# A change to a kernel

A Trainium2 kernel in raw Bass. Each change is traced through the code before it is run; then its result is given, and at the end why.

## The inputs

The reference program's inputs, by name, type and shape:

~~~text
x: float32 [128, 64, 128]
ctx_1024: float32 [128, 64, 128]
_lenS2: int32 [128]
mask_BxS_bf1: bool [128, 64]
L0_attn_WQ: float32 [128, 128]
L0_attn_bQ: float32 [128]
L0_attn_WK: float32 [128, 128]
L0_attn_bK: float32 [128]
L0_attn_WV: float32 [128, 128]
L0_attn_bV: float32 [128]
L0_attn_WO: float32 [8, 128]
L0_attn_bO: float32 [128]
L0_xattn_Wq: float32 [128, 128]
L0_xattn_bq: float32 [128]
L0_xattn_Wk: float32 [128, 128]
L0_xattn_bk: float32 [128]
L0_xattn_Wv: float32 [128, 128]
L0_xattn_bv: float32 [128]
L0_xattn_Wo: float32 [128, 128]
L0_xattn_bo: float32 [128]
L0_ffn_w1: float32 [512, 128]
L0_ffn_conv_w: float32 [512, 1, 3]
L0_ffn_conv_b: float32 [512]
L0_ffn_w2: float32 [128, 512]
L1_attn_Wq: float32 [128, 128]
L1_attn_bq: float32 [128]
L1_attn_Wk: float32 [128, 128]
L1_attn_bk: float32 [128]
L1_attn_Wv: float32 [128, 128]
L1_attn_bv: float32 [128]
L1_attn_Wo: float32 [128, 128]
L1_attn_bo: float32 [128]
L1_attn_gamma: float32 [128]
L1_attn_beta: float32 [128]
L1_xattn_Wq: float32 [128, 128]
L1_xattn_bq: float32 [128]
L1_xattn_Wk: float32 [128, 128]
L1_xattn_bk: float32 [128]
L1_xattn_Wv: float32 [128, 128]
L1_xattn_bv: float32 [128]
L1_xattn_Wf: float32 [128, 128]
L1_xattn_bf: float32 [128]
L1_ffn_router_w: float32 [8, 128]
L1_ffn_gate_proj: float32 [8, 128, 352]
L1_ffn_up_proj: float32 [8, 128, 352]
L1_ffn_down_proj: float32 [8, 352, 128]
L2_attn_ln1_w: float32 [4, 128]
L2_attn_tm_mix_k: float32 [4, 1, 1, 128]
L2_attn_tm_mix_v: float32 [4, 1, 1, 128]
L2_attn_tm_mix_r: float32 [4, 1, 1, 128]
L2_attn_tm_k_w: float32 [4, 128, 128]
L2_attn_tm_v_w: float32 [4, 128, 128]
L2_attn_tm_r_w: float32 [4, 128, 128]
L2_attn_tm_o_w: float32 [4, 128, 128]
L2_attn_time_decay: float32 [4, 128]
L2_attn_time_first: float32 [4, 128]
L2_attn_ln2_w: float32 [4, 128]
L2_attn_cm_mix_k: float32 [4, 1, 1, 128]
L2_attn_cm_mix_r: float32 [4, 1, 1, 128]
L2_attn_cm_k_w: float32 [4, 512, 128]
L2_attn_cm_v_w: float32 [4, 128, 512]
L2_attn_cm_r_w: float32 [4, 128, 128]
L2_attn_lnf_w: float32 [128]
L2_xattn_W: float32 [128, 128]
L2_xattn_b: float32 [128]
L2_ffn_Wg: float32 [128, 8]
L2_ffn_bg: float32 [8]
L2_ffn_W1: float32 [8, 128, 512]
L2_ffn_b1: float32 [8, 512]
L2_ffn_W2: float32 [8, 512, 128]
L2_ffn_b2: float32 [8, 128]
L3_attn_Wq: float32 [128, 128]
L3_attn_bq: float32 [128]
L3_attn_Wk: float32 [128, 128]
L3_attn_bk: float32 [128]
L3_attn_Wv: float32 [128, 128]
L3_attn_bv: float32 [128]
L3_attn_rel_emb: float32 [16, 511]
L3_xattn_Wq1: float32 [128, 512]
L3_xattn_Wk1: float32 [128, 512]
L3_xattn_Wv1: float32 [128, 512]
L3_xattn_Wk2: float32 [128, 512]
L3_xattn_Wv2: float32 [128, 512]
L3_xattn_Wo: float32 [512, 128]
L3_xattn_bo: float32 [128]
L3_ffn_slot_query: float32 [1, 16, 128]
L3_ffn_d_Wq: float32 [128, 128]
L3_ffn_d_Wk: float32 [128, 128]
L3_ffn_d_Wv: float32 [128, 128]
L3_ffn_d_Wo: float32 [128, 128]
L3_ffn_d_bq: float32 [128]
L3_ffn_d_bk: float32 [128]
L3_ffn_d_bv: float32 [128]
L3_ffn_d_bo: float32 [128]
L3_ffn_c_Wq: float32 [128, 128]
L3_ffn_c_Wk: float32 [128, 128]
L3_ffn_c_Wv: float32 [128, 128]
L3_ffn_c_Wo: float32 [128, 128]
L3_ffn_c_bq: float32 [128]
L3_ffn_c_bk: float32 [128]
L3_ffn_c_bv: float32 [128]
L3_ffn_c_bo: float32 [128]
L3_ffn_e_ln_g: float32 [16, 128]
L3_ffn_e_ln_b: float32 [16, 128]
L3_ffn_e_W1: float32 [16, 128, 512]
L3_ffn_e_b1: float32 [16, 512]
L3_ffn_e_Wg: float32 [16, 128, 512]
L3_ffn_e_bg: float32 [16, 512]
L3_ffn_e_W2: float32 [16, 512, 128]
L3_ffn_e_b2: float32 [16, 128]
~~~

## The kernel

This version passes the check below. Parts that the changes do not touch are left out, as marked.

~~~python
from contextlib import ExitStack
import numpy as np
import concourse.bass as bass
from concourse import mybir
F32 = mybir.dt.float32
U8 = mybir.dt.uint8
I32 = mybir.dt.int32
ALU = mybir.AluOpType
ACT = mybir.ActivationFunctionType
AX = mybir.AxisListType.X
P = 128
B, S = 128, 64
T = B * S
# ... lines 14 to 17 left out
class Scope:
# ... lines 19 to 24 left out
    def sb(self, name, shape, dt=F32):
        return self.ctx.enter_context(self.nc.sbuf_tensor(f"{self.name}_{name}", shape, dt))
    def sbs(self, name, shape, dt=F32):
        return [self.sb(f"{name}{u}", shape, dt) for u in range(self.flights)]
    def psum(self, name):
        return [self.ctx.enter_context(self.nc.psum_tensor(f"{self.name}_{name}{u}", [P, 8 // self.flights, BANK],
                                                           F32)) for u in range(self.flights)]
    def sem(self, name):
        self.semaphores.append(self.nc.alloc_semaphore(f"{self.name}_{name}"))
        return self.semaphores[-1]
# ... lines 35 to 48 left out
    def __init__(self, s, name, width, k, mean, var, eps, after=None):
# ... lines 50 to 95 left out
    for _, _, step, at in sorted(steps, key=lambda s: s[:2]):
# ... lines 97 to 106 left out
def staggered(turns, period, *steps):
    for _, j, m in sorted((m * period + place, j, m) for j, (place, _) in enumerate(steps) for m in range(turns)):
        steps[j][1](m)
def interleaved(*groups):
    order = sorted((start + (m - first) * period + place, g, j, m) for g, (first, turns, start, period, steps) in enumerate(groups)
                   for j, (place, _) in enumerate(steps) for m in range(first, first + turns))
    for _, g, j, m in order:
        groups[g][4][j][1](m)
# ... lines 115 to 142 left out
def mha(nc, k, name, cross, w, col, scale, at, out_mult=1.0, has_wo=True, add_q=False, bias=None,
        rowmask=None, centred=True, arriving=None, early=None, ahead=(), in_place=False):
    CT = 256
    NB, NT = CT // S, T // CT
    with ExitStack() as ctx:
# ... lines 148 to 162 left out
        ps = ctx.enter_context(nc.psum_tensor(f"{name}_ps", [P, 8, BANK], F32))
        loaded, bias_loaded, zeroed, w_steps, weights, bk_ready, bo_mm, bo_ready = (s.sem(x) for x in (
            "loaded", "bias_loaded", "zeroed", "w_steps", "weights", "bk_ready", "bo_mm", "bo_ready"))
# ... lines 166 to 172 left out
        block = ctx.enter_context(nc.Block())
        xres, cols = k["x"], k["cols"]
        src = k["ctx"] if cross else xres
        PERIOD, place = at
# ... lines 177 to 272 left out
        def _(pe):
# ... lines 274 to 289 left out
            def values(t):
# ... lines 291 to 444 left out
                    dve.tensor_tensor(wx[:], W[3][:], k["center"][:], ALU.add).then_inc(weights, 1)
# ... lines 446 to 517 left out
def wide_mha(nc, k, name, cross, w, col, scale, at, out_mult=1.0, has_wo=True, add_q=False, bias=None,
        rowmask=None, centred=True, arriving=None, early=None, ahead=(), by_dve=()):
    CT = 256
    NB, NT = CT // S, T // CT
    with ExitStack() as ctx:
# ... lines 523 to 537 left out
        ps = ctx.enter_context(nc.psum_tensor(f"{name}_ps", [P, 8, BANK], F32))
        loaded, bias_loaded, zeroed, w_steps, weights, bk_ready, bo_mm, bo_ready = (s.sem(x) for x in (
            "loaded", "bias_loaded", "zeroed", "w_steps", "weights", "bk_ready", "bo_mm", "bo_ready"))
# ... lines 541 to 548 left out
        block = ctx.enter_context(nc.Block())
        xres, cols = k["x"], k["cols"]
        src = k["ctx"] if cross else xres
        PERIOD, place = at
# ... lines 553 to 806 left out
                    dve.tensor_tensor(wx[:], W[3][:], k["center"][:], ALU.add).then_inc(weights, 1)
# ... lines 808 to 871 left out
def quantised_ffn(nc, k, early):
    CT, NS, HT = 512, 4, 4
    NT, CLOSE_AFTER = T // CT, 5
    with ExitStack() as ctx:
# ... lines 876 to 886 left out
        ps = ctx.enter_context(nc.psum_tensor("L0_ffn_ps", [P, 8, BANK], F32))
        round_set, w_abs, w_total, w_steps, w_ready = (s.sem(x) for x in (
            "round_set", "w_abs", "w_total", "w_steps", "w_ready"))
# ... lines 890 to 895 left out
        block = ctx.enter_context(nc.Block())
        xres, ident = k["x"], k["ident"]
# ... lines 898 to 915 left out
        def _(pool):
            def hidden_back(half):
                def step(t):
                    u = t % 2
                    pool.wait_ge(aq_half[half], t + 1)
                    for j in (2 * half, 2 * half + 1):
                        m = pool.tensor_scalar(aq[u][:, j, :], aq[u][:, j, :], ROUND, qinv[u][:, 1, j:j + 1],
                                               ALU.subtract, ALU.mult)
                    m.then_inc(aq_ready[half], 1)
                return step
            staggered(NT, 14.4, (33.5, hidden_back(0)), (35.7, hidden_back(1)))
        @block.tensor
        def _(pe):
# ... lines 929 to 980 left out
            def contract(t):
                pe.wait_ge(aT_ready[0], t + 1)
                pe.wait_ge(aT_ready[1], t + 1)
                if t >= 1:
                    pe.wait_ge(var_ready, t)
                if t >= CLOSE_AFTER + 1:
                    pe.wait_ge(closed, t - CLOSE_AFTER)
                for a in range(HT):
                    m = pe.matmul(ps[:, 7, :], w2[:, a, :], aT[t % 2][:, a, :], start=(a == 0), stop=(a == HT - 1))
                m.then_inc(y_mm, 1)
# ... lines 991 to 1010 left out
        def _(act):
# ... lines 1012 to 1018 left out
            def quantise_tokens(t):
# ... lines 1020 to 1023 left out
                for j in range(NS):
                    m = act.activation(xq[u][:, j, :], ps[:, 6, j * P:(j + 1) * P], ACT.Identity, bias=half_round[:],
                                       scale=qs[u][:, 0, j:j + 1])
# ... lines 1027 to 1173 left out
def linear_attention(nc, k, early, col):
    CT, NS = 512, 4
    NB, NT = CT // S, T // CT
    with ExitStack() as ctx:
# ... lines 1178 to 1183 left out
        kv, at = s.sbs("kv", [P, 2, NS, P]), s.sbs("at", [P, CT])
        ra, sa, h, rb, sb = (s.sbs(n, [P, CT]) for n in ("ra", "sa", "h", "rb", "sb"))
        ps = ctx.enter_context(nc.psum_tensor("L1_attn_ps", [P, 8, BANK], F32))
        w_steps, w_ready, c_mm, c_ready = (s.sem(n) for n in ("w_steps", "w_ready", "c_mm", "c_ready"))
# ... lines 1188 to 1195 left out
        block = ctx.enter_context(nc.Block())
        xres, ident, cols = k["x"], k["ident"], k["cols"]
# ... lines 1198 to 1202 left out
        def _(pool):
            def scale_keys(t):
                pool.wait_ge(ks_ready, t + 1)
                pool.tensor_tensor(fk[t % 2][:], fk[t % 2][:], ks[t % 2][:], ALU.mult).then_inc(k_ready, 1)
            staggered(NT, 10.5, (0.0, scale_keys))
        @block.tensor
        def _(pe):
# ... lines 1210 to 1212 left out
            def keys(t):
# ... lines 1214 to 1220 left out
            def values(t):
# ... lines 1222 to 1340 left out
            dve.tensor_scalar(turned[:], k["center"][:], cc("gamma"), None, ALU.mult).then_inc(w_ready, 1)
# ... lines 1342 to 1404 left out
def routed_experts(nc, k, d, name, early, ahead=()):
    gated = name == "L1_ffn"
    NE, NT, RING = 8, T // P, 8
    SLOTS = 2 * NT + NE
    TURNS = SLOTS // RING
    F = d[name + "_up"].shape[2]
    FT = -(-F // P)
    rows = [min(P, F - P * a) for a in range(FT)]
    UP = 2 * F if gated else F
    CT, NQ, QT = 4 * P, T // (4 * P), 4
    xrows = nc.dram_tensor(name + "_xrows", (T, P), F32, kind="Internal").ap()
    yrows = nc.dram_tensor(name + "_yrows", ((2 * NT + SLOTS) * P, P), F32, kind="Internal").ap()
    with ExitStack() as ctx:
# ... lines 1418 to 1424 left out
        iota, ticket, before, total_of, resets, dump, rank = (
# ... lines 1426 to 1449 left out
        ps = s.psum("ps")
# ... lines 1451 to 1462 left out
        half_sum, weighed, mixed, xc_mm, sq_ready, var_mm, ln_ready, rs_ready, closed = (s.sem(x) for x in (
            "half_sum", "weighed", "mixed", "xc_mm", "sq_ready", "var_mm", "ln_ready", "rs_ready", "closed"))
        block = ctx.enter_context(nc.Block())
        xres, ident = k["x"], k["ident"]
# ... lines 1467 to 1495 left out
        def _(pool):
            pool.wait_ge(table, 2)
            for v in range(4):
                pool.wait_ge(row_stored[v], 16 * len(parts3[v::4]))
            def gather(t):
                if t >= RING:
                    pool.wait_ge(x_mm, t - RING + 1)
                pool.indirect_dma_start(xg[t % RING][:], None, xrows,
                                        bass.IndirectOffsetOnAxis(ap=take[:, t:t + 1], axis=0)) \
                    .then_inc(gathered[t % RING], 16)
            def scatter(t):
                pool.wait_ge(y_ready, t + 2)
                pool.indirect_dma_start(yrows, bass.IndirectOffsetOnAxis(ap=put[:, t:t + 1], axis=0),
                                        yo[t % RING][:], None).then_inc(scattered[t % RING], 16)
            staggered(SLOTS, 1, (0, gather), (8.5, scatter))
        @block.tensor
        def _(pe):
# ... lines 1513 to 1520 left out
            for c, hot in enumerate((hot1, hot2)):
                pe.wait_ge(hot_ready, c + 1)
                flat = hot[:].rearrange("p e j -> p (e j)")
# ... lines 1524 to 1533 left out
            def tokens(t):
                pe.wait_ge(gathered[t % RING], 16 * (t // RING + 1))
                pe.wait_ge(xT_ready, t + 1)
                pe.transpose(ps[0][:, 3, 0:P], xg[t % RING][:], ident[:]).then_inc(x_mm, 1)
# ... lines 1538 to 1551 left out
            def contract(t):
                u = t % 2
                at = pe.value_load(bias_at[0:1, t:t + 1], min_val=0, max_val=(NE - 1) * P)
                if t == 0:
                    pe.wait_ge(centered, 1)
                pe.wait_ge(mT_ready[u], t // 2 + 1)
                pe.wait_ge(y_ready, t + 1)
                for a in range(FT):
                    g = pe.matmul(ps[1][:, 3, 0:P], mT[u][0:rows[a], a * P:(a + 1) * P],
                                  down[a][:, bass.ds(at, P)], start=(a == 0), stop=(a == FT - 1))
                g.then_inc(y_mm, 1)
# ... lines 1563 to 1668 left out
        def _(dve):
# ... lines 1670 to 1805 left out
            def mix(q):
# ... lines 1807 to 1818 left out
                z.then_inc(mixed, 1)
            def close(q):
                dve.wait_ge(rs_ready, q + 1)
                dve.tensor_tensor(xres[:, q * CT:(q + 1) * CT], ps[q // 2 % 2][:, q % 2, :], rs[q % 3], ALU.mult) \
                    .then_inc(closed, 1)
            staggered(NQ, 2.7, (0, mix), (8.0, close))
def rwkv(nc, k, d, ahead=()):
    NL, CT = 4, 512
    NT, NB, S1, FT = T // CT, CT // S, S + 1, 4
    TURNS, PERIOD = NL * NT, 17.9
    END, END_PERIOD = TURNS * PERIOD + -1.0, 7.184657726639579
    LOW, GAP, RANGE = -1e38, 40.0, -40.0
    with ExitStack() as ctx:
# ... lines 1832 to 1838 stand in the diff
                                  s.sb("cold", [P, NL, 2]))
        rate, decay = s.sb("rate", [P, NL]), s.sb("decay", [P, NL, NB, S])
        wo_mean, lnf, endw = s.sb("wo_mean", [P, NL]), s.sb("lnf", [P, 1]), s.sb("endw", [P, P])
        sqa, rsa, sqb, rsb = (s.sb(x, [P, CT]) for x in ("sqa", "rsa", "sqb", "rsb"))
# ... lines 1843 to 1853 stand in the diff
        ab_arg, ab_ready, g_raw, g_arg, g_ready, bv_ready, den_ready, num_ready, gv_ready, top, low, low_r = (
            s.sem(x) for x in ("ab_arg", "ab_ready", "g_raw", "g_arg", "g_ready", "bv_ready", "den_ready", "num_ready",
# ... lines 1856 to 1872 stand in the diff
            return t.rearrange("p b t -> p (b t)")
        @block.sync
        def _(sp):
            wkvro, cols = d["L2_attn_wkvro"], d["L2_attn_col"]
            sp.dma_start(col[:], cols.rearrange("l p j -> p l j")).then_inc(col_loaded, 16)
            sp.dma_start(lnf[:], d["L2_attn_lnf"]).then_inc(col_loaded, 16)
# ... lines 1879 to 1885 stand in the diff
            for stage in ahead:
# ... lines 1887 to 1896 stand in the diff
                    pe.wait_ge(ln1, m)
                pe.matmul(ps[:, 0, :], avg[:], sqa[:], start=True, stop=True).then_inc(var1_mm, 1)
            def mixed_in(bank, j, l):
                pe.matmul(ps[:, bank, :], now[:, 3 * l + j, :], hp1[:, :, 1:S1], start=True, stop=False)
                return pe.matmul(ps[:, bank, :], old[:, 3 * l + j, :], hp1[:, :, 0:S], start=False, stop=True)
            def keys(m):
                pe.wait_ge(h1, m + 1)
                if m % NT == 0:
                    pe.wait_ge(ready, m // NT + 1)
                    pe.wait_ge(w_loaded[m // NT], 16 * LOADS)
# ... lines 1907 to 1910 left out
            def values(m):
                pe.wait_ge(h1, m + 1)
# ... lines 1913 to 1916 left out
            def receptance(m):
                pe.wait_ge(rmixed, m + 1)
                if m:
                    pe.wait_ge(rc, m)
                pe.matmul(ps[:, 4, :], now[:, 3 * at(m)[0] + 2, :], rmix[:], start=True, stop=True).then_inc(r_mm, 1)
            def output(m):
                pe.wait_ge(wkv, m + 1)
                if m:
                    pe.wait_ge(ln2, m)
                pe.matmul(ps[:, 1, :], wo[:, at(m)[0], :], gv[:], start=True, stop=True).then_inc(o_mm, 1)
            def variance2(m):
                pe.wait_ge(sq2, m + 1)
                pe.matmul(ps[:, 1, :], avg[:], sqb[:], start=True, stop=True).then_inc(var2_mm, 1)
            def hidden(m, half):
                pe.wait_ge(mixed, m + 1)
                if half:
                    pe.wait_ge(relu, 2 * m + 1)
                elif m:
                    pe.wait_ge(xc3, m)
                for a in (2 * half, 2 * half + 1):
                    r = pe.matmul(ps[:, 5 + a % 2, :], wck[:, at(m)[0], a * P:(a + 1) * P], mix[:], start=True, stop=True)
# ... lines 1938 to 1950 stand in the diff
                    r = pe.matmul(ps[:, 7, :], wcv[:, at(m)[0], a, :], rl[:, a, :], start=(a == 0), stop=(a == FT - 1))
                r.then_inc(vv_mm, 1)
            def centred(m):
                pe.wait_ge(z, m + 1)
                pe.matmul(ps[:, 5, :], center[:], er2[:], start=True, stop=True).then_inc(z_mm, 1)
            def end_sum(m):
                e = m - TURNS
                bank = 2 + e % 2
                pe.wait_ge(h1, m + 1)
                if e == 0:
                    pe.wait_ge(ab_arg, TURNS)
                    pe.wait_ge(g_raw, TURNS)
                elif e == 1:
                    pe.wait_ge(bv_ready, TURNS)
                    pe.wait_ge(gv_ready, TURNS)
                else:
                    pe.wait_ge(eclosed, e - 1)
                pe.matmul(ps[:, bank, :], center[:], xres[:, e * CT:(e + 1) * CT], start=True, stop=False)
                pe.matmul(ps[:, bank, :], endw[:], hp1[:, :, 1:S1], start=False, stop=True).then_inc(er_mm, 1)
            def end_variance2(m):
                e = m - TURNS
                pe.wait_ge(esq2, e + 1)
                if e:
                    pe.wait_ge(eln2, e)
# ... lines 1975 to 1982 stand in the diff
                            (70.8, lambda m: contract(m, 1)), (76.1, centred))),
                        (TURNS, NT, END, END_PERIOD, ((3.2, variance1), (16.2, end_sum), (21.2, end_variance2))))
        @block.scalar
        def _(act):
# ... lines 1987 to 2003 stand in the diff
                    act.wait_ge(h1, m)
                act.activation(rsa[:], ps[:, 0, :], ACT.Ln, bias=eps).then_inc(ln1, 1)
                act.wait_ge(ln1, m + 1)
                act.activation(rsa[:], rsa[:], ACT.Exp, scale=-0.5).then_inc(rs1, 1)
            def half_mixed_r(m):
                l = at(m)[0]
                act.wait_ge(h1, m + 1)
                if m % NT == 0:
                    act.wait_ge(ready, m // NT + 1)
                if m:
                    act.wait_ge(r_mm, m)
                act.activation(flat(rmix[:]), hp1[:, :, 1:S1], ACT.Identity, scale=tnow[:, l, 2:3]).then_inc(half_rmix, 1)
            def exp_r(m):
                act.wait_ge(rc, m + 1)
                act.activation(er[:], er[:], ACT.Exp, scale=-1.0).then_inc(er_exp, 1)
            def ln_r(m):
                act.wait_ge(er_exp, m + 1)
                act.activation(er[:], er[:], ACT.Ln, bias=1.0).then_inc(er_ready, 1)
            def exp_ab(m):
# ... lines 2023 to 2025 left out
            def exp_g(m):
                act.wait_ge(g_arg, m + 1)
                act.activation(ex[:, 0, :, 1:S], ex[:, 0, :, 1:S], ACT.Exp).then_inc(g_ready, 1)
            def ln_denominator(m):
                act.wait_ge(low, m + 1)
                if m:
                    act.wait_ge(wkv, m)
                act.activation(tokens(dl[:]), dn[:], ACT.Ln).then_inc(ln_low, 1)
            def reciprocal(m):
                act.wait_ge(low_r, m + 1)
                act.activation(tokens(dl[:]), tokens(dl[:]), ACT.Exp, scale=-1.0).then_inc(rec, 1)
            def square2(m):
                act.wait_ge(xc2, m + 1)
                if m:
                    act.wait_ge(var2_mm, m)
                act.activation(sqb[:], xw[:, at(m)[1]], ACT.Square).then_inc(sq2, 1)
            def rstd2(m):
                act.wait_ge(var2_mm, m + 1)
                if m:
                    act.wait_ge(h2, m)
                act.activation(rsb[:], ps[:, 1, :], ACT.Ln, bias=eps).then_inc(ln2, 1)
                act.wait_ge(ln2, m + 1)
                act.activation(rsb[:], rsb[:], ACT.Exp, scale=-0.5).then_inc(rs2, 1)
            def half_mixed(m):
                l = at(m)[0]
                act.wait_ge(h2, m + 1)
# ... lines 2052 to 2065 stand in the diff
            def ln_rr(m):
                act.wait_ge(er2_exp, m + 1)
                act.activation(er2[:], er2[:], ACT.Ln, bias=1.0).then_inc(er2_ln, 1)
            def sigmoid_rr(m):
                act.wait_ge(er2_ln, m + 1)
                act.activation(er2[:], er2[:], ACT.Exp, scale=-1.0).then_inc(er2_ready, 1)
            def end_square2(m):
                e = m - TURNS
# ... lines 2074 to 2076 left out
                else:
                    act.wait_ge(r_mm, TURNS)
                act.activation(rmix[:], ps[:, 2 + e % 2, :], ACT.Square).then_inc(esq2, 1)
            def end_rstd2(m):
                e = m - TURNS
                act.wait_ge(evar2, e + 1)
                if e:
                    act.wait_ge(eclosed, e)
                else:
                    act.wait_ge(ab_arg, TURNS)
                    act.wait_ge(g_raw, TURNS)
# ... lines 2088 to 2102 stand in the diff
                dve.memset(t[:, :, 0:1], 0.0)
            for j, first_token in enumerate((1.0, 0.0, 1.0)):
                dve.memset(ex[:, j, :, 0:1], first_token)
            dve.memset(flat(dn[:])[:, :, 0:1], 1.0)
            dve.memset(decay[:], 0.0).then_inc(w_steps, 1)
            steps = [1]
            def then(instruction):
                steps[0] += 1
# ... lines 2111 to 2115 left out
            dve.wait_ge(rate_exp, 1)
            dve.wait_ge(col_loaded, 32)
            then(dve.tensor_scalar(rate[:], rate[:], -1.0, None, ALU.mult))
            then(dve.tensor_tensor(tnow[:], col[:, :, 1:4], each(col[:, :, 0:1], [P, NL, 3]), ALU.mult))
            then(dve.tensor_tensor(told[:], each(col[:, :, 0:1], [P, NL, 3]), tnow[:], ALU.subtract))
            then(dve.tensor_tensor(cnow[:], col[:, :, 7:9], each(col[:, :, 6:7], [P, NL, 2]), ALU.mult))
            then(dve.tensor_tensor(cold[:], each(col[:, :, 6:7], [P, NL, 2]), cnow[:], ALU.subtract))
            then(dve.tensor_scalar(endw[:], center[:], lnf[:, 0:1], None, ALU.mult))
            for l in range(NL):
                then(dve.tensor_scalar(decay[:, l, :, :], decay[:, l, :, :], rate[:, l:l + 1], None, ALU.add))
            then(dve.memset(decay[:, :, :, 0:1].rearrange("p l b o -> p (l b) o"), LOW))
            def prepare(l):
                dve.wait_ge(w_loaded[l], 16 * LOADS)
# ... lines 2129 to 2136 stand in the diff
                dve.sem_inc(ready, 1)
            prepare(0)
            def normal1(m):
                dve.wait_ge(rs1, m + 1)
                if m > TURNS:
                    dve.wait_ge(er_mm, m - TURNS)
                elif m:
# ... lines 2144 to 2150 stand in the diff
                dve.scalar_tensor_tensor(flat(rmix[:]), hp1[:, :, 0:S], told[:, l, 2:3], flat(rmix[:]), ALU.mult, ALU.add) \
                    .then_inc(rmixed, 1)
            def clamp_r(m):
                dve.wait_ge(r_mm, m + 1)
                if m:
                    dve.wait_ge(low_r, m)
                dve.tensor_scalar(er[:], ps[:, 4, :], RANGE, None, ALU.max).then_inc(rc, 1)
            def running_max(m):
# ... lines 2159 to 2162 left out
                dve.tensor_tensor_scan(tokens(mm[:]), tokens(decay[:, at(m)[0], :, :]), ps[:, 2, :], LOW, ALU.add, ALU.max) \
                    .then_inc(mx, 1)
            def exponents_ab(m):
                l = at(m)[0]
                dve.wait_ge(mx, m + 1)
                if m:
                    dve.wait_ge(num_ready, m)
                    dve.wait_ge(den_ready, m)
                dve.scalar_tensor_tensor(ex[:, 1, :, 1:S], mm[:, :, 0:S - 1], rate[:, l:l + 1], mm[:, :, 1:S], ALU.add, ALU.subtract)
                dve.tensor_tensor(ex[:, 2, :, 1:S], flat(ps[:, 2, :])[:, :, 1:S], mm[:, :, 1:S], ALU.subtract).then_inc(ab_arg, 1)
            def exponent_g(m):
# ... lines 2174 to 2180 left out
            def clamp_g(m):
                dve.wait_ge(g_raw, m + 1)
                dve.tensor_scalar(ex[:, 0, :, 1:S], ex[:, 0, :, 1:S], GAP, None, ALU.min).then_inc(g_arg, 1)
            def weighted(m):
# ... lines 2185 to 2189 left out
            def scan_den(m):
                dve.wait_ge(ab_ready, m + 1)
                if m:
                    dve.wait_ge(low, m)
                dve.tensor_tensor_scan(tokens(den[:]), tokens(ex[:, 1, :, :]), tokens(ex[:, 2, :, :]), 0.0, ALU.mult, ALU.add) \
                    .then_inc(den_ready, 1)
            def scan_num(m):
                dve.wait_ge(bv_ready, m + 1)
                if m:
                    dve.wait_ge(top, m)
                dve.tensor_tensor_scan(tokens(num[:]), tokens(ex[:, 1, :, :]), tokens(bv[:]), 0.0, ALU.mult, ALU.add) \
                    .then_inc(num_ready, 1)
            def bonus(m):
                dve.wait_ge(g_ready, m + 1)
                dve.wait_ge(v_mm, m + 1)
                if m:
                    dve.wait_ge(o_mm, m)
                dve.tensor_tensor(flat(gv[:]), ex[:, 0, :, :], flat(ps[:, 3, :]), ALU.mult).then_inc(gv_ready, 1)
            def numerator(m):
# ... lines 2209 to 2241 stand in the diff
                    dve.wait_ge(z_mm, m)
                dve.tensor_scalar(er2[:], ps[:, 7, :], -40.0, None, ALU.max).then_inc(rrc, 1)
            def gated(m):
                dve.wait_ge(er2_ready, m + 1)
                dve.wait_ge(vv_mm, 2 * m + 2)
                dve.tensor_tensor(er2[:], er2[:], ps[:, 7, :], ALU.mult).then_inc(z, 1)
            def residual2(m):
                dve.wait_ge(z_mm, m + 1)
                dve.tensor_tensor(xw[:, at(m)[1]], xw[:, at(m)[1]], ps[:, 5, :], ALU.add).then_inc(xc3, 1)
            def end_close(m):
                e = m - TURNS
                dve.wait_ge(ers2, e + 1)
                dve.wait_ge(er_mm, e + 1)
                dve.tensor_tensor(xres[:, e * CT:(e + 1) * CT], ps[:, 2 + e % 2, :], tokens(mm[:]), ALU.mult).then_inc(eclosed, 1)
# ... lines 2256 to 2263 stand in the diff
def padded_attention(nc, k, d, col, early, ahead):
    CT = 512
    NB, NP, NT, RING = CT // S, CT // P, T // CT, 4
    SCALE = float(P) ** -0.5
    with ExitStack() as ctx:
        s = Scope(nc, ctx, "L2_xattn")
        W, w_mean, bo = early.tile["w"], s.sb("w_mean", [P, 1]), s.sb("bo", [P, 1])
        length, lengthf = early.tile["length"], s.sb("lengthf", [P, S])
        iota_q, iota_k = early.tile["iota_q"], early.tile["iota_k"]
        qm = s.sb("qm", [P, S])
        masks, E, PT = s.sbs("masks", [P, NP, S]), s.sbs("E", [P, NP, S]), s.sbs("PT", [P, 2, P])
        ct = [s.sb(f"ct{v}", [P, 2, 2, P]) for v in range(RING)]
        mx, z, rz = s.sbs("mx", [P, NP]), s.sbs("z", [P, NP]), s.sbs("rz", [P, NP])
        at, sq, rs = s.sbs("at", [P, CT]), s.sbs("sq", [P, CT]), s.sbs("rs", [P, CT])
        ps = ctx.enter_context(nc.psum_tensor("L2_xattn_ps", [P, 8, BANK], F32))
        w_steps, weights, b_mm, b_ready, mask_steps = (s.sem(x) for x in (
            "w_steps", "weights", "b_mm", "b_ready", "mask_steps"))
# ... lines 2281 to 2287 left out
        block = ctx.enter_context(nc.Block())
        xres, cres, ident, cols = k["x"], k["ctx"], k["ident"], k["cols"]
        tokens = d["ctx_tokens"]
# ... lines 2291 to 2293 left out
        def _(sp):
            for stage in ahead:
                stage.load(sp)
            for t in range(NT):
                if t >= RING:
                    sp.wait_ge(o_mm, t - RING + 1)
                for j in range(2):
                    for half in range(2):
                        b = t * NB + 4 * j + 2 * half
                        sp.dma_start(ct[t % RING][64 * half:64 * half + 64, j, :, :],
                                     tokens[b:b + 2].rearrange("b k f -> k b f")).then_inc(ct_loaded[t % RING], 16)
        @block.gpsimd
        def _(pool):
            def weigh(t):
                u = t % 2
                pool.wait_ge(rz_ready, t + 1)
                pool.tensor_tensor(E[u][:], E[u][:], rz[u][:].rearrange("p (a o) -> p a o", o=1).to_broadcast([P, NP, S]),
                                   ALU.mult).then_inc(p_ready, 1)
            staggered(NT, 4.4, (9.7, weigh))
# ... lines 2313 to 2454 left out
def joint_attention(nc, k, early, col):
    CT, NB, HP, DJ = 256, 4, 4, 64
    INNER = 2 * HP * DJ
    NT = T // CT
    with ExitStack() as ctx:
        s = Scope(nc, ctx, "L3_xattn")
        wq, wk1, wk2, wv1, wv2, wo = (early.tile[n] for n in ("wq", "wk1", "wk2", "wv1", "wv2", "wo"))
# ... lines 2462 to 2468 left out
        ps = ctx.enter_context(nc.psum_tensor("L3_xattn_ps", [P, 8, BANK], F32))
# ... lines 2470 to 2478 left out
        block = ctx.enter_context(nc.Block())
        xres, cres, ident, cols = k["x"], k["ctx"], k["ident"], k["cols"]
# ... lines 2481 to 2501 left out
        def flat(banks):
            return banks.rearrange("p a c -> p (a c)")
        @block.gpsimd
        def _(pool):
            def normalise(j):
                def step(t):
                    u = t % 2
                    pool.wait_ge(rz_ready[j], t + 1)
                    pool.tensor_tensor(E[u][:, j], E[u][:, j],
                                       rz[u][:, j].rearrange("p (a o) -> p a o", o=1).to_broadcast([P, 8, P]),
                                       ALU.mult).then_inc(norm_ready[j], 1)
                return step
            staggered(NT, 16.6, (26.8, normalise(0)), (40.8, normalise(1)))
        @block.tensor
        def _(pe):
# ... lines 2517 to 2525 left out
            def values(j, sem):
# ... lines 2527 to 2726 left out
def slot_experts(nc, k, d, col, out, stored):
    CT, NP, NS, NE, FT = 512, 4, 16, 16, 4
    NB, NT, HELD = CT // S, T // CT, 8
    SCALE = DH ** -0.5
    cols, xres, ident = k["cols"], k["x"], k["ident"]
# ... lines 2732 to 2753 left out
def slot_gather(nc, k, d, cc, x_of, slots, load_expert, ecol, ecol_loaded):
    CT, NP, NS = 512, 4, 16
    NB, NT, HELD = CT // S, T // CT, 8
    SCALE = DH ** -0.5
    xres, ident = k["x"], k["ident"]
    with ExitStack() as ctx:
# ... lines 2760 to 2769 left out
        D, half = s.sbs("D", [P, NB, 8, NS]), s.sbs("half", [P, NB, 4, NS])
        ps = ctx.enter_context(nc.psum_tensor("L3_gather_ps", [P, 8, BANK], F32))
# ... lines 2772 to 2776 left out
        block = ctx.enter_context(nc.Block())
        @block.sync
        def _(sp):
            for tile, n in zip(W, "qkvo"):
                sp.dma_start(tile[:], d["L3_ffn_d_W" + n]).then_inc(loaded, 16)
            sp.dma_start(slotT[:], d["L3_ffn_slotT"]).then_inc(loaded, 16)
            sp.dma_start(rows[:], d["const_head_rows"]).then_inc(loaded, 16)
            sp.dma_start(diag[:], d["const_half_rows"]).then_inc(loaded, 16)
            sp.dma_start(ecol[:], d["L3_ffn_ecol"].rearrange("e p j -> p e j")).then_inc(ecol_loaded, 16)
            for e in range(HELD):
                load_expert(sp, e)
        @block.gpsimd
        def _(pool):
            def weigh(t):
                u = t % 2
                pool.wait_ge(rz_ready, t + 1)
                e3 = E[u][:].rearrange("p t b k -> p (t b) k")
                pool.tensor_tensor(e3, e3, rz[u][:].rearrange("p (a o) -> p a o", o=1).to_broadcast([P, 2 * NB, S]), ALU.mult) \
                    .then_inc(p_ready, 1)
            def add_halves(t):
                u = t % 2
                pool.wait_ge(d_ready, t + 1)
                if t >= 2:
                    pool.wait_ge(y_mm, t - 1)
                pool.tensor_tensor(half[u][:], D[u][:, :, 0:4, :], D[u][:, :, 4:8, :], ALU.add).then_inc(half_ready, 1)
            staggered(NT, 7.0, (11.2, weigh), (25.2, add_halves))
        @block.tensor
        def _(pe):
# ... lines 2805 to 2821 left out
            def values(t):
# ... lines 2823 to 2860 left out
        def _(act):
            act.preload_act_table(ACT.Exp)
            def copy_values(t):
                act.wait_ge(v_mm, t + 1)
                if t >= 2:
                    act.wait_ge(o_mm, t - 1)
                act.activation(Vt[t % 2][:].rearrange("p a c -> p (a c)"), ps[:, 6, :], ACT.Copy).then_inc(v_ready, 1)
            def exponentials(t):
                act.wait_ge(sub_ready, t + 1)
                for j in range(2):
                    m = act.activation(E[t % 2][:, j], E[t % 2][:, j], ACT.Exp, bias=shift[:, j, 0:1])
                m.then_inc(exp_ready, 1)
            def copy_turned(t):
                act.wait_ge(t_mm, t + 1)
                if t >= 2:
                    act.wait_ge(o_mm, t - 1)
                act.activation(PT[t % 2][:].rearrange("p j b c -> p j (b c)"), ps[:, 2:4, :], ACT.Copy).then_inc(pt_ready, 1)
            staggered(NT, 7.0, (6.0, copy_values), (0.0, exponentials), (11.4, copy_turned))
# ... lines 2879 to 2935 left out
def slot_mlps(nc, k, slots, load_expert, w, w_loaded, ecol, ecol_loaded, ahead):
    NS, NE, FT, HELD, NQ = 16, 16, 4, 8, 4
    w1, wg, w2 = w
    with ExitStack() as ctx:
# ... lines 2940 to 2943 left out
        ps = ctx.enter_context(nc.psum_tensor("L3_mlps_ps", [P, 8, BANK], F32))
# ... lines 2945 to 2948 left out
        block = ctx.enter_context(nc.Block())
        flat = slots[:].rearrange("p s b -> p (s b)")
        h_flat = hn[:].rearrange("p s b -> p (s b)")
        @block.sync
        def _(sp):
            ahead.load(sp)
            for e in range(HELD, NE):
                sp.wait_ge(y_mm, e - HELD + 1)
                load_expert(sp, e)
        @block.tensor
        def _(pe):
# ... lines 2960 to 2976 left out
            def contract(e):
                pe.wait_ge(m_ready, e + 1)
                if e >= 2:
                    pe.wait_ge(closed, e - 1)
                for a in range(FT):
                    r = pe.matmul(ps[:, 4 + e % 2, 0:B], w2[e % HELD][:, a, :], m[e % 2][:, a * B:(a + 1) * B],
                                  start=(a == 0), stop=(a == FT - 1))
                r.then_inc(y_mm, 1)
# ... lines 2985 to 3010 left out
        def _(dve):
# ... lines 3012 to 3015 left out
            def scale(e):
# ... lines 3017 to 3033 left out
def slot_combine(nc, k, early, cc, x_of, slots, out, stored):
    CT, NP, NS = 512, 4, 16
    NB, NT = CT // S, T // CT
# ... lines 3037 to 3048 left out
        at, sq, rs = s.sbs("at", [P, CT]), s.sbs("sq", [P, CT]), s.sbs("rs", [P, CT])
        ps = ctx.enter_context(nc.psum_tensor("L3_combine_ps", [P, 8, BANK], F32))
        w_steps, weights, b_mm, b_ready, k2_mm, v2_mm, k2_ready, v2_ready = (s.sem(x) for x in (
            "w_steps", "weights", "b_mm", "b_ready", "k2_mm", "v2_mm", "k2_ready", "v2_ready"))
# ... lines 3053 to 3058 left out
        block = ctx.enter_context(nc.Block())
        @block.sync
        def _(sp):
            for q in range(OUT_PIECES):
                c = slice(q * T // OUT_PIECES, (q + 1) * T // OUT_PIECES)
                sp.wait_ge(closed, (q + 1) * NT // OUT_PIECES)
                sp.dma_start(out[:, c], k["x"][:, c]).then_inc(stored, 16)
            sp.wait_ge(stored, 16 * OUT_PIECES)
# ... lines 3067 to 3254 left out
def program(nc, d, col, out):
    with ExitStack() as ctx:
# ... lines 3257 to 3267 left out
            def _(sp):
                for n in FIRST:
                    sp.dma_start(k[n][:], d["const_" + n]).then_inc(first, 16)
                sp.dma_start(k["cols"][:], d["cols"]).then_inc(first, 16)
                sp.wait_ge(first, 16 * (len(FIRST) + 1))
# ... lines 3273 to 3281 left out
        with ExitStack() as front:
# ... lines 3283 to 3290 left out
            gated = Early(nc, front, "L1_ffn_early", **expert_weights("L1_ffn", d["L1_ffn_up"].shape[2]))
# ... lines 3292 to 3304 left out
        with ExitStack() as middle:
# ... lines 3306 to 3314 left out
            joint = Early(nc, middle, "L3_xattn_early",
                          wo=([P, 4, P], F32, d["L3_xattn_Wo"].rearrange("(a p) o -> p a o", p=P)),
# ... lines 3317 to 3422 left out
~~~

## The check

Each version is built for the chip and then run in the instruction-level simulator with its race detector on. The run must end, and the outputs must be finite and agree with the reference within bounds. A version can fail by a data race, a semaphore race, a deadlock, NaN or inf, wrong values, a read of memory that it has not written, or a refusal by the build. The simulator fills memory that was never written with NaN and refuses most reads of bytes that still belong to an earlier tile.

## Change 1, to the kernel above

~~~diff
--- before.py
+++ after.py
@@ -1832,7 +1832,7 @@
         s = Scope(nc, ctx, "L2_attn", flights=1)
         xw = s.sb("xw", [P, T])
         now, old = s.sb("now", [P, NL * 3, P]), s.sb("old", [P, NL * 3, P])
-        rnow, rold = s.sb("rnow", [P, NL, P]), s.sb("rold", [P, NL, P])
+        rnow = s.sb("rnow", [P, NL, P])
         wo, wck, wcv = s.sb("wo", [P, NL, P]), s.sb("wck", [P, NL, FT * P]), s.sb("wcv", [P, NL, FT, P])
         col = s.sb("col", [P, NL, 9])
         tnow, told, cnow, cold = (s.sb("tnow", [P, NL, 3]), s.sb("told", [P, NL, 3]), s.sb("cnow", [P, NL, 2]),
@@ -1843,11 +1843,10 @@
         hp1, hp2 = s.sb("hp1", [P, NB, S1]), s.sb("hp2", [P, NB, S1])
         mm, num, den, dl = (s.sb(x, [P, NB, S]) for x in ("mm", "num", "den", "dl"))
         ex, bv = s.sb("ex", [P, 3, NB, S]), s.sb("bv", [P, NB, S])
-        gv, dn, er, er2, mix, rmix = (s.sb(x, [P, CT]) for x in ("gv", "dn", "er", "er2", "mix", "rmix"))
+        gv, dn, er, er2, mix, rmix, rmix2 = (s.sb(x, [P, CT]) for x in ("gv", "dn", "er", "er2", "mix", "rmix", "rmix2"))
         rl = s.sb("rl", [P, FT, CT])
         ps = s.psum("ps")[0]
-        col_loaded, w_steps, rate_exp, ready, c_mm, entered = (s.sem(x) for x in (
-            "col_loaded", "w_steps", "rate_exp", "ready", "c_mm", "entered"))
+        col_loaded, w_steps, rate_exp, ready = (s.sem(x) for x in ("col_loaded", "w_steps", "rate_exp", "ready"))
         w_loaded = [s.sem(f"w_loaded{l}") for l in range(NL)]
         sq1, var1_mm, ln1, rs1, h1, k_mm, v_mm, r_mm, rc, er_exp, er_ready, mx = (s.sem(x) for x in (
             "sq1", "var1_mm", "ln1", "rs1", "h1", "k_mm", "v_mm", "r_mm", "rc", "er_exp", "er_ready", "mx"))
@@ -1856,17 +1855,20 @@
                                "gv_ready", "top", "low", "low_r"))
         ln_low, rec, wkv, o_mm, xc2, sq2, var2_mm, ln2, rs2, h2, half_mix, mixed = (s.sem(x) for x in (
             "ln_low", "rec", "wkv", "o_mm", "xc2", "sq2", "var2_mm", "ln2", "rs2", "h2", "half_mix", "mixed"))
-        half_rmix, rmixed = s.sem("half_rmix"), s.sem("rmixed")
-        kka_mm, kkb_mm, rr_mm, relu, sr, vv_mm, rrc, er2_exp, er2_ln, er2_ready, z, z_mm, xc3 = (s.sem(x) for x in (
-            "kka_mm", "kkb_mm", "rr_mm", "relu", "sr", "vv_mm", "rrc", "er2_exp", "er2_ln", "er2_ready", "z", "z_mm",
-            "xc3"))
+        half_rmix, rmixed, half_rmix2, rmixed2 = (s.sem(x) for x in ("half_rmix", "rmixed", "half_rmix2", "rmixed2"))
+        kka_mm, kkb_mm, rr_mm, relu, sra, srb, vv_mm, rrc, er2_exp, er2_ln, er2_ready, z, z_mm, xc3 = (s.sem(x) for x in (
+            "kka_mm", "kkb_mm", "rr_mm", "relu", "sra", "srb", "vv_mm", "rrc", "er2_exp", "er2_ln", "er2_ready", "z",
+            "z_mm", "xc3"))
         er_mm, esq2, evar2, eln2, ers2, eclosed = (s.sem(x) for x in ("er_mm", "esq2", "evar2", "eln2", "ers2", "eclosed"))
         block = ctx.enter_context(nc.Block())
         xres, center, avg, eps = k["x"], k["center"], k["avg"], k["eps5"]
-        LOADS = 7
+        LOADS = 6
         def at(m):
             l, n = divmod(m, NT)
             return l, slice(n * CT, (n + 1) * CT)
+        def before(m):
+            l, tokens_of = at(m)
+            return (xres if l == 0 else xw)[:, tokens_of]
         def flat(t):
             return t.rearrange("p (b t) -> p b t", t=S)
         def tokens(t):
@@ -1879,7 +1881,7 @@
             for l in range(NL):
                 for half in (now, old):
                     sp.dma_start(half[:, 3 * l:3 * l + 3, :], wkvro[l, :, 0:3, :]).then_inc(w_loaded[l], 16)
-                for tile, j in ((wo, 3), (rnow, 4), (rold, 4)):
+                for tile, j in ((wo, 3), (rnow, 4)):
                     sp.dma_start(tile[:, l, :], wkvro[l, :, j, :]).then_inc(w_loaded[l], 16)
                 sp.dma_start(wck[:, l, :], d["L2_attn_wck"][l]).then_inc(w_loaded[l], 16)
                 sp.dma_start(wcv[:, l, :, :], d["L2_attn_wcv"][l].rearrange("(a p) o -> p a o", p=P)).then_inc(w_loaded[l], 16)
@@ -1887,10 +1889,6 @@
                 stage.load(sp)
         @block.tensor
         def _(pe):
-            def enter(m):
-                if m:
-                    pe.wait_ge(ln1, m)
-                pe.matmul(ps[:, 0, :], center[:], xres[:, m * CT:(m + 1) * CT], start=True, stop=True).then_inc(c_mm, 1)
             def variance1(m):
                 pe.wait_ge(sq1, m + 1)
                 if m:
@@ -1938,13 +1936,12 @@
                 r.then_inc((kka_mm, kkb_mm)[half], 1)
             def receptance2(m):
                 l = at(m)[0]
-                pe.wait_ge(h2, m + 1)
+                pe.wait_ge(rmixed2, m + 1)
                 if m:
                     pe.wait_ge(z, m)
-                pe.matmul(ps[:, 7, :], rnow[:, l, :], hp2[:, :, 1:S1], start=True, stop=False)
-                pe.matmul(ps[:, 7, :], rold[:, l, :], hp2[:, :, 0:S], start=False, stop=True).then_inc(rr_mm, 1)
+                pe.matmul(ps[:, 7, :], rnow[:, l, :], rmix2[:], start=True, stop=True).then_inc(rr_mm, 1)
             def contract(m, half):
-                pe.wait_ge(sr, 2 * m + 1 + half)
+                pe.wait_ge((sra, srb)[half], m + 1)
                 if not half:
                     pe.wait_ge(rrc, m + 1)
                 for a in (2 * half, 2 * half + 1):
@@ -1975,8 +1972,7 @@
                 else:
                     pe.wait_ge(rc, TURNS)
                 pe.matmul(ps[:, 4, :], avg[:], rmix[:], start=True, stop=True).then_inc(evar2, 1)
-            interleaved((0, NT, 0, PERIOD, ((0.0, enter),)),
-                        (0, TURNS, 0, PERIOD, (
+            interleaved((0, TURNS, 0, PERIOD, (
                             (10.1, variance1), (20.6, keys), (25.6, values), (24.1, receptance), (44.6, output),
                             (52.6, variance2), (59.8, lambda m: hidden(m, 0)), (58.7, receptance2),
                             (63.5, lambda m: hidden(m, 1)), (70.3, lambda m: contract(m, 0)),
@@ -1987,17 +1983,12 @@
             act.preload_act_table_set("natural_log_exp_and_others")
             act.wait_ge(col_loaded, 32)
             act.activation(rate[:], col[:, :, 4], ACT.Exp).then_inc(rate_exp, 1)
-            def copy_entered(m):
-                act.wait_ge(c_mm, m + 1)
-                act.activation(xw[:, m * CT:(m + 1) * CT], ps[:, 0, :], ACT.Copy).then_inc(entered, 1)
             def square1(m):
-                if m < NT:
-                    act.wait_ge(entered, m + 1)
-                else:
+                if m >= NT:
                     act.wait_ge(xc3, m - NT + 1)
                 if m:
                     act.wait_ge(var1_mm, m)
-                act.activation(sqa[:], xw[:, at(m)[1]], ACT.Square).then_inc(sq1, 1)
+                act.activation(sqa[:], before(m), ACT.Square).then_inc(sq1, 1)
             def rstd1(m):
                 act.wait_ge(var1_mm, m + 1)
                 if m:
@@ -2052,14 +2043,20 @@
                 if m:
                     act.wait_ge(kkb_mm, m)
                 act.activation(flat(mix[:]), hp2[:, :, 1:S1], ACT.Identity, scale=cnow[:, l, 0:1]).then_inc(half_mix, 1)
+            def half_mixed_r2(m):
+                l = at(m)[0]
+                act.wait_ge(h2, m + 1)
+                if m:
+                    act.wait_ge(rr_mm, m)
+                act.activation(flat(rmix2[:]), hp2[:, :, 1:S1], ACT.Identity, scale=cnow[:, l, 1:2]).then_inc(half_rmix2, 1)
             def rectified(m, half):
                 act.wait_ge((kka_mm, kkb_mm)[half], m + 1)
                 if m:
                     act.wait_ge(vv_mm, 2 * m - 1 + half)
                 act.activation(rl[:, 2 * half:2 * half + 2, :], ps[:, 5:7, :], ACT.Relu).then_inc(relu, 1)
-            def squared(m, half):
-                act.wait_ge(relu, 2 * m + 1 + half)
-                act.activation(rl[:, 2 * half:2 * half + 2, :], rl[:, 2 * half:2 * half + 2, :], ACT.Square).then_inc(sr, 1)
+            def squared(m):
+                act.wait_ge(relu, 2 * m + 1)
+                act.activation(rl[:, 0:2, :], rl[:, 0:2, :], ACT.Square).then_inc(sra, 1)
             def exp_rr(m):
                 act.wait_ge(rrc, m + 1)
                 act.activation(er2[:], er2[:], ACT.Exp, scale=-1.0).then_inc(er2_exp, 1)
@@ -2088,15 +2085,37 @@
                 act.activation(tokens(mm[:]), ps[:, 4, :], ACT.Ln, bias=eps).then_inc(eln2, 1)
                 act.wait_ge(eln2, e + 1)
                 act.activation(tokens(mm[:]), tokens(mm[:]), ACT.Exp, scale=-0.5).then_inc(ers2, 1)
-            interleaved((0, NT, 0, PERIOD, ((4.2, copy_entered),)),
-                        (0, TURNS, 0, PERIOD, (
+            interleaved((0, TURNS, 0, PERIOD, (
                             (5.4, square1), (20.8, half_mixed_r), (16.8, rstd1), (28.1, exp_r), (36.8, ln_r),
                             (38.5, ln_denominator), (31.6, exp_ab), (30.3, exp_g), (41.1, reciprocal),
-                            (50.5, square2), (53.2, rstd2), (57.8, half_mixed),
-                            (62.7, lambda m: rectified(m, 0)), (63.4, lambda m: squared(m, 0)),
-                            (67.5, lambda m: rectified(m, 1)), (69.9, lambda m: squared(m, 1)),
+                            (50.5, square2), (53.2, rstd2), (57.8, half_mixed), (57.9, half_mixed_r2), (62.7, lambda m: rectified(m, 0)), (63.4, squared),
+                            (67.5, lambda m: rectified(m, 1)),
                             (61.6, exp_rr), (62.1, ln_rr), (63.9, sigmoid_rr))),
                         (TURNS, NT, END, END_PERIOD, ((0.0, square1), (6.8, rstd1), (17.5, end_square2), (24.4, end_rstd2))))
+        @block.gpsimd
+        def _(pool):
+            def denominator(m):
+                pool.wait_ge(g_ready, m + 1)
+                pool.wait_ge(den_ready, m + 1)
+                if m:
+                    pool.wait_ge(ln_low, m)
+                pool.tensor_tensor(flat(dn[:])[:, :, 1:S], ex[:, 0, :, 1:S], den[:, :, 0:S - 1], ALU.add).then_inc(low, 1)
+            def denominator_r(m):
+                pool.wait_ge(ln_low, m + 1)
+                pool.wait_ge(er_ready, m + 1)
+                pool.tensor_tensor(tokens(dl[:]), er[:], tokens(dl[:]), ALU.add).then_inc(low_r, 1)
+            def quotient(m):
+                pool.wait_ge(rec, m + 1)
+                pool.wait_ge(top, m + 1)
+                pool.tensor_tensor(gv[:], gv[:], tokens(dl[:]), ALU.mult).then_inc(wkv, 1)
+            def normal2(m):
+                pool.wait_ge(rs2, m + 1)
+                if m:
+                    pool.wait_ge(mixed, m)
+                    pool.wait_ge(rmixed2, m)
+                pool.tensor_tensor(hp2[:, :, 1:S1], flat(xw[:, at(m)[1]]), flat(rsb[:]), ALU.mult).then_inc(h2, 1)
+            pool.wait_ge(w_steps, 1)
+            staggered(TURNS, PERIOD, (39.1, denominator), (42.8, denominator_r), (49.4, quotient), (60.2, normal2))
         @block.vector
         def _(dve):
             for t in (hp1, hp2):
@@ -2129,8 +2148,6 @@
                 for w, c in ((now, tnow), (old, told)):
                     kv = w[:, 3 * l:3 * l + 2, :]
                     dve.tensor_tensor(kv, kv, each(c[:, l, 0:2].rearrange("p (j o) -> p j o", o=1), [P, 2, P]), ALU.mult)
-                for w, c in ((rnow, cnow), (rold, cold)):
-                    dve.tensor_scalar(w[:, l, :], w[:, l, :], c[:, l, 1:2], None, ALU.mult)
                 then(dve.tensor_reduce(wo_mean[:, l:l + 1], wo[:, l, :], AX, ALU.add))
                 then(dve.tensor_scalar(wo_mean[:, l:l + 1], wo_mean[:, l:l + 1], 1.0 / P, None, ALU.mult))
                 then(dve.tensor_scalar(wo[:, l, :], wo[:, l, :], wo_mean[:, l:l + 1], None, ALU.subtract))
@@ -2144,7 +2161,7 @@
                     dve.wait_ge(k_mm, m)
                     dve.wait_ge(v_mm, m)
                     dve.wait_ge(rmixed, m)
-                dve.tensor_tensor(hp1[:, :, 1:S1], flat(xw[:, at(m)[1]]), flat(rsa[:]), ALU.mult).then_inc(h1, 1)
+                dve.tensor_tensor(hp1[:, :, 1:S1], flat(before(m)), flat(rsa[:]), ALU.mult).then_inc(h1, 1)
             def mix_r(m):
                 l = at(m)[0]
                 dve.wait_ge(half_rmix, m + 1)
@@ -2209,33 +2226,22 @@
                 dve.wait_ge(gv_ready, m + 1)
                 dve.wait_ge(num_ready, m + 1)
                 dve.tensor_tensor(flat(gv[:])[:, :, 1:S], flat(gv[:])[:, :, 1:S], num[:, :, 0:S - 1], ALU.add).then_inc(top, 1)
-            def denominator(m):
-                dve.wait_ge(g_ready, m + 1)
-                dve.wait_ge(den_ready, m + 1)
-                if m:
-                    dve.wait_ge(ln_low, m)
-                dve.tensor_tensor(flat(dn[:])[:, :, 1:S], ex[:, 0, :, 1:S], den[:, :, 0:S - 1], ALU.add).then_inc(low, 1)
-            def denominator_r(m):
-                dve.wait_ge(ln_low, m + 1)
-                dve.wait_ge(er_ready, m + 1)
-                dve.tensor_tensor(tokens(dl[:]), er[:], tokens(dl[:]), ALU.add).then_inc(low_r, 1)
-            def quotient(m):
-                dve.wait_ge(rec, m + 1)
-                dve.wait_ge(top, m + 1)
-                dve.tensor_tensor(gv[:], gv[:], tokens(dl[:]), ALU.mult).then_inc(wkv, 1)
             def residual1(m):
                 dve.wait_ge(o_mm, m + 1)
-                dve.tensor_tensor(xw[:, at(m)[1]], xw[:, at(m)[1]], ps[:, 1, :], ALU.add).then_inc(xc2, 1)
-            def normal2(m):
-                dve.wait_ge(rs2, m + 1)
-                if m:
-                    dve.wait_ge(rr_mm, m)
-                dve.tensor_tensor(hp2[:, :, 1:S1], flat(xw[:, at(m)[1]]), flat(rsb[:]), ALU.mult).then_inc(h2, 1)
+                dve.tensor_tensor(xw[:, at(m)[1]], before(m), ps[:, 1, :], ALU.add).then_inc(xc2, 1)
             def mix_k(m):
                 l = at(m)[0]
                 dve.wait_ge(half_mix, m + 1)
                 dve.scalar_tensor_tensor(flat(mix[:]), hp2[:, :, 0:S], cold[:, l, 0:1], flat(mix[:]), ALU.mult, ALU.add) \
                     .then_inc(mixed, 1)
+            def mix_r2(m):
+                l = at(m)[0]
+                dve.wait_ge(half_rmix2, m + 1)
+                dve.scalar_tensor_tensor(flat(rmix2[:]), hp2[:, :, 0:S], cold[:, l, 1:2], flat(rmix2[:]), ALU.mult, ALU.add) \
+                    .then_inc(rmixed2, 1)
+            def squared(m):
+                dve.wait_ge(relu, 2 * m + 2)
+                dve.tensor_tensor(rl[:, 2:4, :], rl[:, 2:4, :], rl[:, 2:4, :], ALU.mult).then_inc(srb, 1)
             def clamp_rr(m):
                 dve.wait_ge(rr_mm, m + 1)
                 if m:
@@ -2256,8 +2262,8 @@
             interleaved((0, TURNS, 0, PERIOD, (
                             (21.3, normal1), (30.4, mix_r), (32.3, clamp_r), (31.0, running_max), (34.3, exponents_ab),
                             (31.9, exponent_g), (32.7, clamp_g), (37.0, weighted), (37.7, scan_den), (38.2, scan_num),
-                            (34.9, bonus), (40.0, numerator), (39.1, denominator), (42.8, denominator_r),
-                            (49.4, quotient), (52.7, residual1), (60.2, normal2), (62.6, mix_k), (66.0, clamp_rr),
+                            (34.9, bonus), (40.0, numerator), (52.7, residual1), (62.6, mix_k), (62.7, mix_r2), (69.9, squared),
+                            (66.0, clamp_rr),
                             (75.9, gated), (80.3, residual2))),
                         (1, NL - 1, PERIOD, PERIOD, ((21.3, prepare),)),
                         (TURNS, NT, END, END_PERIOD, ((15.8, normal1), (33.6, end_close))))
~~~

### Trace

1. The diff, hunk by hunk.
- `rold` is dropped; `rmix2` [P, CT] is added.
- `c_mm` and `entered` go; `half_rmix2`, `rmixed2`, `sra` and `srb` come, the last two replacing `sr`.
- `LOADS` goes from 7 to 6; `before(m)` picks `xres` for l = 0, else `xw`.
- The load loop drops `rold`.
- PE: `enter` goes; `receptance2` becomes one matmul on `rmix2` into bank 7; `contract` waits on `sra` or `srb`.
- ACT: `copy_entered` goes; `square1` reads `before(m)`; `half_mixed_r2` comes; `squared` keeps only `rl[:, 0:2]`.
- Pool: a new block takes `denominator`, `denominator_r`, `quotient` and `normal2`.
- DVE: those four leave; `mix_r2` and `squared` on `rl[:, 2:4]` arrive at 62.7 and 69.9; `prepare` stops scaling `rnow`; `normal1` and `residual1` read `before(m)`.

2. Does `LOADS = 6` match? Per layer the transfers are now, old, wo, rnow, wck and wcv: six, 96 counts. `keys` waits for 16 * 6 = 96 before any PE read of that layer. Agreed.

3. Is uncentred `xres` a wrong value for layer 0? The removed `enter` formed `center @ xres`. The previous stage's `close` writes `xres` as a PSUM result times `rs`, beside semaphores named `xc_mm` and `var_mm`, which points to a centred product. The matmul itself is left out. No fault is shown here. For l = 0 `residual1` writes every `xw` slice, and `square1` with m >= NT waits for `xc3`, which follows that write, so `xw` is written before it is read.

4. Is the `receptance2` algebra kept? Before, the rows of `rnow` and `rold` were scaled by `cnow[:, l, 1:2]` and `cold[:, l, 1:2]`. Now `rmix2` = cnow·hp2[t] + cold·hp2[t−1] with `rnow` raw. The two agree provided `rold` and `rnow` held the same weights, and both were loaded from `wkvro[l, :, 4, :]`. `cnow` reaches ACT because `half_mixed_r(0)` waited for `ready`.

5. The Pool operands: `dn`, `ex`, `den`, `er`, `dl`, `gv`, `hp2`, `xw` and `rsb` are all SBUF. The Trainium skill's GPSIMD page bars only PSUM, and its warning about reading another core's partitions does not bite, because each elementwise lane stays on its own partitions. Columns 0 of `dn` and `hp2` come from DVE memsets ahead of the one that raises `w_steps` to 1, which Pool awaits.

6. Can `exponent_g(m+1)` overwrite `ex[:, 0]` while Pool's `denominator(m)` still reads it? Its own waits are left out. On DVE it sits at 31.9 + 17.9 = 49.8 relative to m, after `mix_r(m+1)` at 48.3, which waits for `half_rmix` from ACT's `half_mixed_r(m+1)` at 38.7. That follows `ln_denominator(m)` at 38.5, which waits for `low`, m + 1. The read is therefore ordered before the overwrite.

7. Other reuse across Pool. `den` is guarded by `low` in `scan_den`, `er` by `low_r` in `clamp_r`, `dl` by `wkv` in `ln_denominator`, `gv` by `o_mm` in `bonus`, `rsb` by `h2` in `rstd2`, and `hp2` by `mixed` and `rmixed2` in `normal2`. `normal2` reads `xw` through rs2, var2_mm, sq2 and xc2. All are closed. `rmix2` is guarded by `rr_mm` in `half_mixed_r2`.

8. `rl` data: `rectified(m, 1)` waits for `vv_mm` 2m, so `contract(m-1, 1)` has finished, and that waited for `srb`. The halves are disjoint. No race follows.

9. Now the issue order, since `squared` moved to DVE with a wait on ACT. Queues are in order: the Trainium skill's PSUM page calls ScalarE and VectorE queues strict FIFO. `interleaved` sorts by m * 17.9 + place. The DVE wait is `dve.wait_ge(relu, 2 * m + 2)`. For m = 0 it needs relu = 2. Increments in ACT order are `rectified(0, 0)` at 62.7, `rectified(0, 1)` at 67.5 and `rectified(1, 0)` at 80.6, so the second one must be `rectified(0, 1)`.

10. What stands just ahead of `rectified(0, 1)` on ACT? `exp_ab(2)` is at 2 * 17.9 + 31.6 = 67.4, so it is issued first. Its body is left out, but its input is fixed by printed lines: `exponents_ab` writes `ex[:, 1]` and `ex[:, 2]` and signals only `ab_arg`, while `scan_den` takes both after `ab_ready`. The exponential between them must therefore wait for that turn's `exponents_ab`, most likely through `ab_arg`, or the earlier version would race.

11. Where does DVE issue `exponents_ab(2)`? At 2 * 17.9 + 34.3 = 70.1. `squared(0)` is at 69.9, hence ahead of it. The chain on turn 0 reads:
- DVE is held at `squared(0)` (69.9) until relu = 2.
- relu = 2 comes from ACT's `rectified(0, 1)` (67.5).
- ACT is held before that at `exp_ab(2)` (67.4) until ab_arg = 3.
- ab_arg = 3 comes from DVE's `exponents_ab(2)` (70.1), behind `squared(0)`.
This is a closed cycle.

12. Could rounding or a short loop undo it? The gaps are 0.1 on ACT and 0.2 on DVE, far above float error. TURNS is NL * NT = 4 * 16 = 64, so turn 2 exists. The last argument of both lists starts at 0 with first = 0. In the earlier code both `squared` halves sat on ACT behind `rectified`, so DVE did not wait for `relu`, and the same ACT placement was harmless.

13. Does another increment of `ab_arg` or `relu` break the cycle? Both have a single writer function on the printed lines, and no other engine signals them. A middle turn gives the same: `squared(30)` at 606.9 precedes `exponents_ab(32)` at 607.1, while `exp_ab(32)` at 604.4 precedes `rectified(30, 1)` at 604.5. For m = 63 there is no turn 65, so the last turns escape, but turn 0 already blocks.

14. Weighing: the data guards, loads and algebra hold on the printed lines. The wait cycle between ACT and DVE is certain on every schedule, because both queues are in order, and it is met at turn 0. The forecast is that the version stops in the RWKV block. The one inference is the unseen `ab_arg` wait in `exp_ab`, which the data flow makes likely.

Verdict before the run: it deadlocks (chance of passing: 4 in 100).

### Result

The version deadlocked.

~~~text
DeadlockException: Deadlock detected!
simulate(): machine quiescent with 20 timeline(s) still parked — deadlock:
  Core 0: DVE waits for ACT, ACT waits for DVE.
  Core 0: DVE is stuck at I-40101 (TensorTensor, kernel.py:2244): L2_attn_relu (Sem162) is 1 and must be >= 2. ACT I-35561 (Activation, kernel.py:2056) would add 1, but comes 1 instruction after I-35559, where ACT is stuck; 126 more instructions would add to it.
  Core 0: ACT is stuck at I-35559 (Activation, kernel.py:2016): L2_attn_ab_arg (Sem131) is 2 and must be >= 3. DVE I-40106 (TensorTensor, kernel.py:2189) would add 1, but comes 3 instructions after I-40101, where DVE is stuck; 61 more instructions would add to it.
  Core 0: SP is stuck at I-43819 (EventSemaphore, just after kernel.py:45): barrier_Pool_Activation_PE_DVE_SP_release (Sem97) is 0 and 
~~~

## Trying a fix

Step 11 found this cycle. DVE I-40101 is `squared(0)` needing relu 2, and ACT I-35559 is `exp_ab(2)` needing ab_arg 3. `rectified(m, 1)` must precede `exp_ab(m + 2)`, placed at 67.4; 67.3 supplies that and keeps the move to DVE. The SP line is cut.

~~~diff
--- before.py
+++ after.py
@@ -2090,5 +2090,5 @@
                             (38.5, ln_denominator), (31.6, exp_ab), (30.3, exp_g), (41.1, reciprocal),
                             (50.5, square2), (53.2, rstd2), (57.8, half_mixed), (57.9, half_mixed_r2), (62.7, lambda m: rectified(m, 0)), (63.4, squared),
-                            (67.5, lambda m: rectified(m, 1)),
+                            (67.3, lambda m: rectified(m, 1)),
                             (61.6, exp_rr), (62.1, ln_rr), (63.9, sigmoid_rr))),
                         (TURNS, NT, END, END_PERIOD, ((0.0, square1), (6.8, rstd1), (17.5, end_square2), (24.4, end_rstd2))))
~~~

On ACT `rectified(m, 1)` crosses only `exp_ab(m + 2)`. It needs `hidden(m, 1)` at 63.5, whose printed predecessors need DVE steps before 69.9. In the closing turns `squared(63)` at 1197.6 still follows `end_close` of e = 2 at 1192.6 and `normal1(69)` at 1196.3. Data guards stay as they were. The remaining risks are left-out waits and the values of layer 0, which reads `xres` without `center`. Chance of passing: 88 in 100.

The patched version passed the check.

The run confirms that moving `rectified` ahead ends the deadlock and that no second fault shows in the simulator; the patched version was not run on a chip. The patch cures the fault and keeps the change. It gives up the early issue of `exp_ab(m + 2)`, now behind `rectified(m, 1)`. "must precede" is false: placing `squared` on DVE after `exponents_ab(m + 2)`, past 70.1, would break the cycle too.

## Why change 1 failed

The deciding rule is code order on in-order queues: a wait at the head of one queue must not depend on an instruction that stands behind the waiting head of another queue when that head depends in turn on an instruction behind the first wait. Here `squared(0)` on DVE needs `rectified(0, 1)`, which stands behind `exp_ab(2)` on ACT, and `exp_ab(2)` needs `exponents_ab(2)`, which stands behind `squared(0)`. The Trainium skill's PSUM page calls the ScalarE and VectorE queues strict FIFO. In the passing kernel both squarings sat on ACT, so DVE did not wait for `relu` between these places.

On a chip. A chip would therefore hang too (not run).

The trace in hindsight. The forecast was right. Steps 9 to 11 decided it. One sentence is false: step 12 says that the last argument of both lists starts at 0 with first = 0, but that is the first group, `(0, TURNS, 0, PERIOD, (`; the last one starts at `END` with first = `TURNS`. The gaps of 0.1 and 0.2 lie within the first group, so the verdict stands. Step 10 inferred the left-out `ab_arg` wait in `exp_ab`; the message confirms it, with ACT stuck there. Step 13's single-writer claim fits the message: relu 1 + 1 + 126 = 128, ab_arg 2 + 1 + 61 = 64. Step 3 guessed from semaphore names that `xres` arrives centred, and step 6 did without the unseen waits of `exponent_g`; the patched version's pass supports both in the simulator. The trace named no second fault, and the run showed none.

To carry over. When work moves to another in-order engine inside a software-pipelined schedule, take each new cross-engine wait and compare, on both queues, what stands ahead of the waiter and of its producer, including later turns shifted by the period.
